# A change to a kernel

A Trainium2 kernel in raw Bass. Each change is traced through the code before it is run; then its result is given, and at the end why.

## The inputs

From the reference program:

~~~python
kernel_name = 'mk_gnn_preln_d2_gnn_r64_d87d3c'
~~~

The reference program's inputs, by name, type and shape:

~~~text
x: float32 [100000, 128]
src: int32 [25000]
dst: int32 [25000]
edge_attr_64: float32 [25000, 64]
L0_gnn_W1: float32 [384, 128]
L0_gnn_b1: float32 [128]
L0_gnn_W2: float32 [384, 128]
L0_gnn_b2: float32 [128]
L1_gnn_u: float32 [64, 64]
L1_gnn_w1: float32 [256, 256]
L1_gnn_b1: float32 [256]
L1_gnn_w2: float32 [256, 256]
L1_gnn_b2: float32 [256]
L1_gnn_w3: float32 [256, 128]
L1_gnn_b3: float32 [128]
~~~

## The kernel

This version passes the check below. Parts that the changes do not touch are left out, as marked.

~~~python
from contextlib import ExitStack
import concourse.bass as bass
from concourse import mybir
ALU = mybir.AluOpType
ACT = mybir.ActivationFunctionType
F32 = mybir.dt.float32
F32R = mybir.dt.float32r
BF16 = mybir.dt.bfloat16
F16 = mybir.dt.float16
I32 = mybir.dt.int32
P = 128
EPS = 1e-5
SLOPE = 0.01
def gnn_kernel(nc, x, src, dst, edge_attr, W1, b1, W2, b2, u, w1, b1m, w2, b2m, w3, b3, out):
    N, F = x.shape
    E, FA = edge_attr.shape
    H = w1.shape[1]
    HB = H // P
    ROW = F + FA
    T = 4
    BLK = T * P
    EG = 2 * P
    G = (E + EG - 1) // EG
    GS = 2 * EG
    STEPS = 2 * G
    assert F == P and 2 * FA == P and (STEPS - 1) * BLK < N <= STEPS * BLK and STEPS % 4 == 0
    TAIL = E - (G - 1) * EG
    HI = STEPS * T
    NK = HI * P
    assert N + EG <= NK
    DUMP = NK
    NR = NK + GS
    HALF = HI // 2
# ... lines 34 to 39 stand in the diff
    pre1 = nc.dram_tensor("pre1", (NR, F), F32, kind="Internal").ap()
    node1 = nc.dram_tensor("node1", (NR, ROW), F32, kind="Internal").ap()
    xdst = nc.dram_tensor("xdst", (G, P, 2, F), F32, kind="Internal").ap()
    y1 = nc.dram_tensor("y1", (N, F), F32, kind="Internal").ap()
    keyrow = nc.dram_tensor("keyrow", (G, GS), F32, kind="Internal").ap()
    hilorow = nc.dram_tensor("hilorow", (G, 2, GS), F16, kind="Internal").ap()
    with ExitStack() as ctx:
# ... lines 47 to 52 left out
        bank = [ctx.enter_context(nc.psum_tensor(f"bank{i}", [P, 512], F32)) for i in range(8)]
        ident = sb("ident", [P, P])
        later = sb("later", [P, GS])
# ... lines 56 to 59 left out
        b2s = sb("b2s", [P, F])
# ... lines 61 to 74 left out
        keys = sb("keys", [P, 2, 4, G])
# ... lines 76 to 89 left out
        index = sb("index", [P, 4, 4], I32)
# ... lines 91 to 95 left out
        blank = sb("blank", [P, FILL // P, ROW])
        with ExitStack() as stage:
            own = during(stage)
            zeros = own("zeros", [P, 8 * F])
            iota_hi = own("iota_hi", [P, HALF], F16)
            iota_lo = own("iota_lo", [P, 2 * P], F16)
            dumpi = own("dumpi", [P, 4], I32)
            digiti = own("digiti", [P, CH], I32)
            placei = own("placei", [P, P], I32)
            ids_int = own("ids_int", [G, 2, EG], I32)
            ids = own("ids", [G, GS])
            ids_part = own("ids_part", [G, 2, GS], I32)
            ids_hilo = own("ids_hilo", [G, 2, GS], F16)
            keyi = own("keyi", [P, 4 * G], I32)
            part = own("part", [P, 2, 4 * G], I32)
            hilo = own("hilo", [P, 2, 4, G])
            onehot_hi = own("onehot_hi", [P, 4, HALF], BF16)
            onehot_lo = own("onehot_lo", [P, 4, 2 * P], BF16)
# ... lines 114 to 127 stand in the diff
            table = own("table", [CW, 2, 2, CH, P], BF16)
            hilo_all = own("hilo_all", [P, 2, 2, GS], F16)
            upper = own("upper", [CW, 2, CH, GS], BF16)
            lower = own("lower", [P, GS])
# ... lines 132 to 141 left out
        s_w = sem("weights_loaded")
# ... lines 143 to 152 left out
        s_hilo, s_hilorow = sem("ids_split_in_two_digits"), sem("digit_rows_stored")
        s_onehot = sem("onehots_written")
        s_count = sem("onehots_counted")
        s_deg = sem("degrees_ready")
        s_degT = sem("degrees_transposed")
        s_tablehi, s_table = sem("degree_table_rounded"), sem("degree_table_ready")
# ... lines 159 to 161 left out
        s_blank, s_filled = sem("blank_rows_ready"), sem("sums_filled_with_blank_rows")
        a_load, a_store = ([sem(f"a_rows_{n}{q}") for q in range(4)] for n in ("loaded", "stored"))
        a_index = sem("a_index_ready")
        a_pick, a_keep = ([sem(f"a_end_rows_{n}{q}") for q in range(4)] for n in ("gathered", "kept"))
        a_stats, a_moments, a_spread, a_rstd = sem("a_stats"), sem("a_moments"), sem("a_spread"), sem("a_rstd")
        a_centred, a_T, a_hT = sem("a_rows_centred"), sem("a_transposed"), sem("a_hT_copied")
        a_prod, a_out = sem("a_products"), sem("a_rows_out")
        b_index, b_src = sem("b_end_index_ready"), [sem(f"b_src_rows_gathered{b}") for b in range(2)]
# ... lines 170 to 172 left out
        b_centred, b_spread, b_rstd = sem("b_end_rows_centred"), sem("b_spread"), sem("b_rstd")
# ... lines 174 to 184 left out
        c_keyall, c_attr = ([sem(f"c_{n}_loaded{b}") for b in range(2)] for n in ("keys", "edge_attr"))
# ... lines 186 to 202 left out
        def sweep(eng, n, step):
            step(0)
            with eng.Fori(1, n - 2) as j:
                step(j)
            for j in range(n - 2, n):
                step(j)
        class Step:
            def __init__(self, q, r):
                q, self.b = q + r // 4, r % 4
                self.k, self.turn, self.g, self.half = q * 4 + self.b, q + 1, q * 2 + self.b // 2, self.b % 2
                self.known = isinstance(q, int)
                self.exists = not self.known or 0 <= self.k < STEPS
# ... lines 215 to 228 stand in the diff
            return not isinstance(g, int) or g >= n
        def block_of(table, st):
            base = N - BLK if st.last else st.k * BLK
            return table[bass.ds(base, BLK), :].rearrange("(p t) f -> p t f", t=T)
        @block.sync
        def _(sp):
# ... lines 235 to 244 left out
            for k in range(3):
                load(Step(0, k))
            for dst_ap, src_ap in ((W1s[:], W1.rearrange("(c p) f -> p c f", p=P)),
                                   (W2s[:], W2.rearrange("(c p) f -> p c f", p=P)),
                                   (b2s[:], b2.rearrange("(a f) -> a f", a=1).to_broadcast([P, F])),
                                   (w1x[:], w1[0:F, :]), (w1a[0:FA, :], w1[F:ROW, :]), (w1a[FA:P, :], w1[F:ROW, :]),
                                   (w1u[:], w1[ROW:ROW + FA, :]),
# ... lines 252 to 254 left out
                                   (b3s[:], b3.rearrange("(a f) -> a f", a=1).to_broadcast([P, F]))):
                sp.dma_start(dst_ap, src_ap).then_inc(s_w, 16)
# ... lines 257 to 264 left out
            sp.dma_start(hilorow, ids_hilo[:]).then_inc(s_hilorow, 16)
            def tick(at):
                st = at(3)
                if st.exists:
                    sp.wait_ge(a_out, st.k + 1)
                    if st.last:
                        sp.wait_ge(a_store[st.b - 1], 16 * st.turn)
                    sp.dma_start(block_of(pre1, st), node_out[:, st.b, :, 0:F]).then_inc(a_store[st.b], 16)
                st = at(1)
                if st.exists:
                    sp.wait_ge(a_pick[st.b], 16 * st.turn)
                    sp.dma_start(xdst[bass.ds(st.g, 1), :, st.half, :].rearrange("g p f -> (g p) f"), picked[:, st.b, :])\
                        .then_inc(a_keep[st.b], 16)
# ... lines 278 to 286 stand in the diff
                        .then_inc(b_dst[b], 16)
                    if before(g, 2):
                        sp.wait_ge(b_upper, g - 1)
                        sp.wait_ge(b_lower, g - 1)
                    sp.dma_start(hilo_all[:, b], hilorow[bass.ds(g, 1)].to_broadcast([P, 2, GS])).then_inc(b_hilo[b], 16)
# ... lines 292 to 306 stand in the diff
            for b in range(2):
                sp.wait_ge(b_done[b], 64 * G // 2)
            def layer2():
                def loads(g, b, uses):
                    if before(g, 2):
                        sp.wait_ge(c_same, g - 1)
                    sp.dma_start(keyall[:, b, :], keyrow[bass.ds(g, 1), :].to_broadcast([P, GS])).then_inc(c_keyall[b], 16)
                    if before(g, 2):
                        sp.wait_ge(c_mm, g - 1)
                    if isinstance(g, int) and g == G - 1:
                        sp.dma_start(group_msg[:, b, 0, F:ROW], edge_attr[g * EG:g * EG + P, :]).then_inc(c_attr[b], 16)
                        sp.dma_start(group_msg[0:TAIL - P, b, 1, F:ROW], edge_attr[g * EG + P:E, :]).then_inc(c_attr[b], 16)
                    else:
                        for s in range(2):
                            sp.dma_start(group_msg[:, b, s, F:ROW], edge_attr[bass.ds(g * EG + s * P, P), :])\
                                .then_inc(c_attr[b], 16)
                    for i in range(2):
                        if before(g, 2):
                            sp.wait_ge(c_out, g * 2 + i - 3)
                        base = N - BLK if isinstance(g, int) and g == G - 1 and i == 1 else g * 2 * BLK + i * BLK
                        for tile, table in ((rows, pre1), (normed, x)):
                            sp.dma_start(tile[:, 2 * b + i, 0:T, :],
                                         table[bass.ds(base, BLK), :].rearrange("(p t) f -> p t f", t=T))\
# ... lines 330 to 339 left out
                def step(g, b, uses):
                    if not isinstance(g, int) or g + 1 < G:
                        loads(g + 1, 1 - b, uses + b)
                    stores(g, b, uses)
# ... lines 344 to 348 left out
            for q in range(4):
                sp.wait_ge(c_store[q], 16 * STEPS // 4)
            def load(st):
# ... lines 352 to 355 left out
                sp.dma_start(node_out[:, st.b, :, 0:ROW], rows1).then_inc(e_load[st.b], 16)
                sp.dma_start(node_out[:, st.b, :, ROW:F + P], rows1[:, :, F:ROW]).then_inc(e_load[st.b], 16)
            for k in range(2):
                load(Step(0, k))
            def tick(at):
                st = at(-2)
                if st.exists:
                    load(st)
                st = at(4)
                if st.exists:
                    sp.wait_ge(e_out, st.k + 1)
                    if st.last:
                        sp.wait_ge(e_store[st.b - 1], 16 * st.turn)
                    sp.dma_start(block_of(out, st), rows[:, st.b, 0:T, :]).then_inc(e_store[st.b], 16)
            ticks(sp, tick, 4)
            for b in range(4):
                sp.wait_ge(e_store[b], 16 * STEPS // 4)
        @block.gpsimd
        def _(pool):
            pool.iota(ids_int[:], pattern=[[0, 2], [1, EG]], base=N, channel_multiplier=0).then_inc(s_pads, 1)
            pool.memset(zeros[:], 0.0).then_inc(s_pool_const, 1)
            pool.memset(ident[:], 0.0).then_inc(s_pool_const, 1)
# ... lines 378 to 383 left out
            pool.iota(digiti[:], pattern=[[CW, CH]], base=0, channel_multiplier=1).then_inc(s_pool_const, 1)
# ... lines 385 to 388 left out
            pool.affine_select(out=ident[:], in_=ident[:], compare_op=ALU.not_equal, fill=1.0, base=0,
                               pattern=[[-1, P]], channel_multiplier=1).then_inc(s_pool_const, 1)
            pool.affine_select(out=later[:], in_=later[:], compare_op=ALU.is_gt, fill=0.0, base=0,
                               pattern=[[1, GS]], channel_multiplier=-1).then_inc(s_pool_const, 1)
# ... lines 393 to 395 left out
            def pick(st):
                b = st.b
                if st.after(4):
                    pool.wait_ge(a_keep[b], 16 * (st.turn - 1))
                    hold(pool)
                pool.tensor_copy(index[:, b, 3:4], keys[:, 0, st.half, bass.ds(st.g, 1)]).then_inc(a_index, 1)
                pool.wait_ge(a_index, st.k + 1)
                hold(pool)
                pool.indirect_dma_start(picked[:, b, :], None, x,
                                        bass.IndirectOffsetOnAxis(ap=index[:, b, 3:4], axis=0)).then_inc(a_pick[b], 16)
            pool.wait_ge(s_keys, 1)
            def tick(at):
# ... lines 408 to 427 stand in the diff
                    pool.wait_ge(b_copied, g + 1)
                    pool.wait_ge(b_repindex, g + 1)
                    if before(g, 1):
                        last = (uses - 1) if b == 0 else uses
                        pool.wait_ge(b_done[1 - b], last * 64)
                    hold(pool)
# ... lines 434 to 444 stand in the diff
                sweep(pool, G // 2, lambda j: [step(j * 2 + b, b, j + 1) for b in range(2)])
            def layer2():
                def gather_ends(g, b):
                    if before(g, 2):
                        pool.wait_ge(c_endT, g - 1)
                    pool.wait_ge(c_index, g + 1)
                    hold(pool)
                    for s in range(4):
                        pool.indirect_dma_start(ends[:, b, s, :], None, pre1,
                                                bass.IndirectOffsetOnAxis(ap=index[:, b, s:s + 1], axis=0))\
                            .then_inc(c_ends[b], 16)
                def step(g, b, uses):
                    if not isinstance(g, int) or g + 2 < G:
                        gather_ends(g + 2, b)
                    pool.wait_ge(c_copied, g + 1)
                    pool.wait_ge(c_repindex, g + 1)
                    if before(g, 1):
                        last = (uses - 1) if b == 0 else uses
                        pool.wait_ge(c_done[1 - b], last * 64)
                    hold(pool)
                    for s in range(4):
                        pool.indirect_dma_start(node1, bass.IndirectOffsetOnAxis(ap=rep_index[:, b, s:s + 1], axis=0),
                                                summed[:, b, s, :], None, compute_op=ALU.add).then_inc(c_done[b], 16)
# ... lines 468 to 470 left out
                sweep(pool, G // 2, lambda j: [step(j * 2 + b, b, j + 1) for b in range(2)])
# ... lines 472 to 479 left out
            def tick(at):
# ... lines 481 to 493 left out
                if st.exists:
                    for m in range(HB):
# ... lines 496 to 498 left out
                        pool.tensor_tensor(z1_lo[:, st.b % 2, m, :], z1[:, st.b % 2, m, :], z1_hi[:, st.b % 2, m, :].bitcast(F32),
                                           ALU.subtract).then_inc(e_z1lo, 1)
            ticks(pool, tick, 2)
        @block.scalar
        def _(act):
            act.wait_ge(s_keys, 1)
            act.wait_ge(s_eps, 1)
            def tick(at):
                st = at(1)
                if st.exists:
                    act.wait_ge(a_T, st.k + 1)
                    act.activation(hT[:, st.b].rearrange("p s f -> p (s f)"), bank[4 + st.b % 2][:], ACT.Relu).then_inc(a_hT, 1)
                st = at(0)
                if st.exists:
# ... lines 513 to 515 left out
                if st.exists:
                    act.wait_ge(a_prod, st.k + 1)
                    act.wait_ge(a_rstd, st.k + 1)
                    if st.after(4):
                        act.wait_ge(a_store[st.b], 16 * (st.turn - 1))
                    hold(act)
                    for s in range(T):
# ... lines 523 to 533 stand in the diff
                    act.wait_ge(b_negmean, g + 1)
                    if before(g, 2):
                        act.wait_ge(b_T, g - 1)
                    for s in range(4):
                        last = act.activation(normed[:, b, s, :], ends[:, b, s, :], ACT.Identity, bias=negmean[:, b, s:s + 1])
                    last.then_inc(b_centred, 1)
                    if not isinstance(g, int) or g + 2 < G:
                        act.wait_ge(b_src[b], 32 * uses)
                        hold(act)
                        src_index(g + 2, b)
                def transposed(g, b):
                    act.wait_ge(b_T, g + 1)
                    act.activation(hT[:, b].rearrange("p s f -> p (s f)"), bank[0][:], ACT.Relu).then_inc(b_hT, 1)
                def messages(g, b):
                    act.wait_ge(b_prod, g + 1)
                    act.wait_ge(b_scale, g + 1)
                    if before(g, 2):
                        act.wait_ge(b_mm, g - 1)
                    hold(act)
                    for s in range(4):
                        last = act.activation(group_msg[:, b, s, 0:F], bank[1][:, s * P:(s + 1) * P], ACT.Copy,
                                              scale=endscale[:, b, s:s + 1])
                    last.then_inc(b_msg, 1)
                def step(g, b, uses):
                    if not isinstance(g, int) or g + 1 < G:
                        transposed(g + 1, 1 - b)
                    if not isinstance(g, int) or g + 2 < G:
                        centre(g + 2, b, uses + 1)
                    act.wait_ge(b_mm, g + 1)
                    if before(g, 2):
                        act.wait_ge(b_done[b], 64 * (uses - 1))
                    for c in range(2):
                        last = act.activation(summed[:, b, 2 * c:2 * c + 2, 0:F],
                                              bank[4 + c][:].rearrange("p (s f) -> p s f", s=2)[:, :, 0:F],
                                              ACT.Copy)
# ... lines 569 to 585 stand in the diff
            act.wait_ge(s_bias, 48)
            def layer2():
                def end_index(g, b):
                    act.activation(index[:, b, :], keys[:, 0, :, bass.ds(g, 1)].rearrange("p s g -> p (s g)"), ACT.Copy)\
                        .then_inc(c_index, 1)
                def end_rows(g, b):
# ... lines 592 to 594 left out
                    if not isinstance(g, int) or g + 2 < G:
                        end_index(g + 2, b)
                def end_messages(g, b):
                    act.wait_ge(c_endmm, g + 1)
                    if before(g, 2):
                        act.wait_ge(c_mm, g - 1)
                    hold(act)
                    for s in range(4):
                        last = act.activation(group_msg[:, b, s, 0:F], bank[1][:, s * P:(s + 1) * P], ACT.Copy,
                                              scale=recip[:, s, bass.ds(g, 1)])
# ... lines 605 to 609 left out
                def step(g, b, uses):
                    follows = not isinstance(g, int) or g + 1 < G
                    if follows:
                        end_rows(g + 1, 1 - b)
                    node_rows(g, b, 0)
                    if follows:
                        end_messages(g + 1, 1 - b)
                    node_rows(g, b, 1)
# ... lines 618 to 629 left out
            def tick(at):
# ... lines 631 to 646 left out
                if st.exists:
                    act.wait_ge(e_T, st.k + 1)
                    act.activation(h_hi[:], bank[5][:], ACT.Relu).then_inc(e_hi, 1)
                    act.activation(a_parts[:], bank[6][:], ACT.Copy).then_inc(e_ahi, 1)
                st = at(2)
                if st.exists:
                    for m in range(HB):
# ... lines 654 to 656 left out
                        act.activation(z1_hi[:, st.b % 2, m, :], z1[:, st.b % 2, m, :], ACT.Copy).then_inc(e_z1hi, 1)
# ... lines 658 to 664 left out
        def _(dve):
# ... lines 666 to 675 left out
            dve.tensor_scalar(keys[:, 0].rearrange("p s g -> p (s g)"), kk, float(N - 1), None, ALU.min).then_inc(s_keys, 1)
# ... lines 677 to 689 left out
            def moments_of(st, s_stats, s_moments, n):
                dve.wait_ge(s_stats, st.k + 1)
                hold(dve)
# ... lines 693 to 698 left out
            def onehots(st, i):
                s = st.half + 2 * i
                if st.after(2):
                    dve.wait_ge(s_count, 2 * st.k + i - 3)
                dve.tensor_scalar(onehot_lo[:, s, :], iota_lo[:], hilo[:, 1, s, bass.ds(st.g, 1)], None, ALU.is_equal)
                dve.tensor_scalar(onehot_hi[:, s, :], iota_hi[:], hilo[:, 0, s, bass.ds(st.g, 1)], None, ALU.is_equal)\
                    .then_inc(s_onehot, 1)
            def tick(at):
                st, previous = at(0), at(1)
# ... lines 708 to 725 stand in the diff
                    dve.wait_ge(b_dst[b], 16 * uses)
                    for s in range(4):
                        last = dve.bn_stats(stats[:, b, s, :], ends[:, b, s, :])
                    last.then_inc(b_stats, 1)
                    dve.wait_ge(b_stats, g + 1)
                    if before(g, 2):
                        dve.wait_ge(b_spread, g - 1)
                        dve.wait_ge(b_centred, g - 1)
                    hold(dve)
                    for s in range(4):
                        last = dve.bn_aggr(moments[:, b, s, :], stats[:, b, s, :])
                    last.then_inc(b_moments, 1)
                def negated(g, b):
                    dve.wait_ge(b_moments, g + 1)
                    dve.tensor_scalar(negmean[:, b, :], moments[:, b, :, 0], -1.0, None, ALU.mult).then_inc(b_negmean, 1)
                def scales(g, b):
                    dve.wait_ge(b_spread, g + 1)
                    dve.reciprocal(rstd[:, b, :], spread[:, b, :]).then_inc(b_rstd, 1)
                    dve.wait_ge(b_deg, g + 1)
                    hold(dve)
                    rg = recip[:, :, bass.ds(g, 1)].rearrange("p s g -> p (s g)")
                    dve.reciprocal(rg, bank[3][:, 0:4]).then_inc(b_recip, 1)
                    dve.wait_ge(b_recip, g + 1)
                    dve.wait_ge(b_rstd, g + 1)
                    if before(g, 2):
                        dve.wait_ge(b_msg, g - 1)
                    dve.tensor_tensor(endscale[:, b, :], rg, rstd[:, b, :], ALU.mult).then_inc(b_scale, 1)
                def upper_digits(g, b, uses):
                    dve.wait_ge(b_hilo[b], 16 * uses)
                    if before(g, 2):
                        dve.wait_ge(b_looked, g - 1)
                    for r in range(CH):
                        last = dve.tensor_scalar(upper[:, b, r, :], hilo_all[0:CW, b, 0, :], digits[0:CW, r:r + 1], None, ALU.is_equal)
                    last.then_inc(b_upper, 1)
                def lower_digits(g, b):
                    dve.wait_ge(b_looked, g + 1)
                    if before(g, 1):
                        dve.wait_ge(b_deg, g)
                    dve.scalar_tensor_tensor(out=lower[:], in0=hilo_all[:, b, 1, :], scalar=digits[:, 0:1], in1=bank[2][:],
                                             op0=ALU.is_equal, op1=ALU.mult).then_inc(b_lower, 1)
                def repeated(g, b, uses):
# ... lines 767 to 773 left out
                    dve.tensor_tensor(todump[:, b, :], dumpcol[:], keys[:, 1, :, bass.ds(g, 1)].rearrange("p s g -> p (s g)"),
                                      ALU.subtract).then_inc(b_todump, 1)
# ... lines 776 to 780 left out
                def target(g, b, uses):
                    dve.wait_ge(b_todump, g + 1)
                    dve.wait_ge(b_repeats, g + 1)
                    dve.scalar_tensor_tensor(out=todump[:, b, :], in0=repeats[:, b, :], scalar=0.0, in1=todump[:, b, :],
                                             op0=ALU.is_gt, op1=ALU.mult).then_inc(b_moved, 1)
                    dve.wait_ge(b_moved, 2 * g + 1)
                    rk = repkey[:, :, bass.ds(g, 1)].rearrange("p s g -> p (s g)")
                    dve.tensor_tensor(rk, keys[:, 1, :, bass.ds(g, 1)].rearrange("p s g -> p (s g)"), todump[:, b, :], ALU.add)\
                        .then_inc(b_moved, 1)
                    if before(g, 2):
                        dve.wait_ge(b_done[b], 64 * (uses - 1))
                    dve.wait_ge(b_moved, 2 * g + 2)
                    dve.tensor_scalar(rep_index[:, b, :], rk, 0.0, None, ALU.add).then_inc(b_repindex, 1)
                def step(g, b, uses):
                    follows, second = (not isinstance(g, int) or g + n < G for n in (1, 2))
                    if second:
                        end_stats(g + 2, b, uses + 1)
                        negated(g + 2, b)
                    if follows:
                        scales(g + 1, 1 - b)
                    if second:
                        upper_digits(g + 2, b, uses + 1)
                    if follows:
                        repeated(g + 1, 1 - b, uses + b)
                    if second:
# ... lines 806 to 837 stand in the diff
            pairs = ((w1x, w1x_hi, w1x_lo), (w1a, w1a_hi, w1a_lo), (w2s, w2_hi, w2_lo))
            for w, hi, _ in pairs:
                dve.tensor_copy(hi[:], w[:]).then_inc(s_whi, 1)
            dve.wait_ge(s_whi, len(pairs))
            for w, hi, lo in pairs:
                dve.tensor_tensor(lo[:], w[:], hi[:].bitcast(F32), ALU.subtract).then_inc(s_split, 1)
# ... lines 844 to 849 left out
            def layer2():
                def same_as(g, b, uses):
                    dve.wait_ge(c_keyall[b], 16 * uses)
                    if before(g, 2):
                        dve.wait_ge(c_mm, g - 1)
                    for s in range(4):
                        last = dve.tensor_scalar(same[:, b, s, s * P:GS], keyall[:, b, s * P:GS],
                                                 keys[:, 1, s, bass.ds(g, 1)], None, ALU.is_equal)
                    last.then_inc(c_same, 1)
                def node_rows(g, b, uses, i):
# ... lines 860 to 862 left out
                    if before(g, 2):
# ... lines 864 to 866 left out
                def step(g, b, uses):
                    if not isinstance(g, int) or g + 1 < G:
                        same_as(g + 1, 1 - b, uses + b)
                    if before(g, 2):
                        dve.wait_ge(c_done[b], 64 * (uses - 1))
                    dve.tensor_scalar(rep_index[:, b, :], repkey[:, :, bass.ds(g, 1)].rearrange("p s g -> p (s g)"), 0.0, None,
                                      ALU.add).then_inc(c_repindex, 1)
                    dve.wait_ge(c_mm, g + 1)
                    for c in range(2):
                        last = dve.tensor_copy(summed[:, b, 2 * c:2 * c + 2, :],
                                               bank[6 + c][:].rearrange("p (s f) -> p s f", s=2)[:, :, 0:ROW])
                    last.then_inc(c_copied, 1)
                    for i in range(2):
                        node_rows(g, b, uses, i)
# ... lines 881 to 888 left out
            def tick(at):
# ... lines 890 to 932 left out
        def _(pe):
# ... lines 934 to 939 left out
            pe.wait_ge(s_w, 16 * 11)
            def dense_products(st):
                pe.wait_ge(a_hT, st.k + 1)
                if st.after(2):
                    pe.wait_ge(a_out, st.k - 1)
# ... lines 945 to 948 left out
            def dense_transposes(st):
                pe.wait_ge(a_centred, st.k + 1)
                if st.after(2):
                    pe.wait_ge(a_hT, st.k - 1)
                for s in range(T):
                    last = pe.transpose(bank[4 + st.b % 2][:, s * P:(s + 1) * P], normed[:, st.b, s, :], ident[:])
                last.then_inc(a_T, 1)
            def count(st):
                for i in range(2):
                    s = st.half + 2 * i
                    pe.wait_ge(s_onehot, 2 * st.k + i + 1)
                    for h in range(2):
                        last = pe.matmul(bank[2 * i + h][:, 0:HALF], onehot_lo[:, s, h * P:(h + 1) * P], onehot_hi[:, s, :],
                                         start=(st.known and st.k == 0), stop=st.last)
                    last.then_inc(s_count, 1)
            def tick(at):
                if at(2).exists:
# ... lines 966 to 973 stand in the diff
                    if before(g, 1):
                        pe.wait_ge(b_lower, g)
                    for c in range(2):
                        for r in range(CH):
                            for i in range(2):
                                last = pe.matmul(bank[2][:, c * EG:(c + 1) * EG], table[:, c, i, r, :],
                                                 upper[:, b, r, c * EG:(c + 1) * EG],
                                                 start=(r + i == 0), stop=(r == CH - 1 and i == 1))
                    last.then_inc(b_looked, 1)
                def degrees(g):
                    pe.wait_ge(b_lower, g + 1)
                    if before(g, 1):
# ... lines 986 to 989 left out
                def spread_keys(g, b, uses):
                    pe.wait_ge(b_rows[b], 16 * uses)
                    if before(g, 1):
                        pe.wait_ge(b_same, g)
                    pe.matmul(bank[6][:], places[:], digit_rows[:, b, :], start=True, stop=True).then_inc(b_keys, 1)
                def transposes(g, b):
                    pe.wait_ge(b_centred, g + 1)
                    if before(g, 1):
# ... lines 998 to 1001 left out
                def products(g, b):
                    pe.wait_ge(b_hT, g + 1)
                    if before(g, 1):
# ... lines 1005 to 1008 left out
                def sums(g, b):
                    pe.wait_ge(b_same, g + 1)
                    pe.wait_ge(b_msg, g + 1)
                    if before(g, 1):
                        pe.wait_ge(b_copied, g)
                    for i in range(4):
                        for j in range(i + 1):
                            o = bank[4 + i // 2][:, (i % 2) * 256:(i % 2) * 256 + F]
                            last = pe.matmul(o, same[:, b, j, i * P:(i + 1) * P], group_msg[:, b, j, 0:F],
                                             start=(j == 0), stop=(j == i))
                    last.then_inc(b_mm, 1)
                def step(g, b, uses):
                    follows, second = (not isinstance(g, int) or g + n < G for n in (1, 2))
                    if follows:
                        transposes(g + 1, 1 - b)
                        spread_keys(g + 1, 1 - b, uses + b)
                        degrees(g + 1)
                    sums(g, b)
                    if follows:
# ... lines 1028 to 1048 stand in the diff
                def end_transposes(g, b, uses):
                    pe.wait_ge(c_ends[b], 64 * uses)
                    if before(g, 1):
                        pe.wait_ge(c_endhT, g)
                    for s in range(4):
                        last = pe.transpose(bank[0][:, s * P:(s + 1) * P], ends[:, b, s, :], ident[:])
                    last.then_inc(c_endT, 1)
                def end_products(g, b):
                    pe.wait_ge(c_endhT, g + 1)
                    if before(g, 1):
# ... lines 1059 to 1063 left out
                def sums(g, b, uses):
# ... lines 1065 to 1067 left out
                    if before(g, 1):
                        pe.wait_ge(c_copied, g)
                    for i in range(4):
                        for j in range(i + 1):
                            w = ROW if j < 2 else F
                            o = bank[6 + i // 2][:, (i % 2) * 256:(i % 2) * 256 + w]
                            last = pe.matmul(o, same[:, b, j, i * P:(i + 1) * P], group_msg[:, b, j, 0:w],
# ... lines 1075 to 1091 left out
                def step(g, b, uses):
                    follows = not isinstance(g, int) or g + 1 < G
                    sums(g, b, uses)
                    if follows:
                        end_transposes(g + 1, 1 - b, uses + b)
                    node_transposes(g, b, uses, 0)
                    if follows:
                        end_products(g + 1, 1 - b)
                    node_transposes(g, b, uses, 1)
                    for i in range(2):
                        node_products(g, b, i)
# ... lines 1103 to 1114 left out
            pe.wait_ge(c_out, STEPS)
            def tick(at):
# ... lines 1117 to 1183 left out
~~~

## The check

Each version is built for the chip and then run in the instruction-level simulator with its race detector on. The run must end, and the outputs must be finite and agree with the reference within bounds. A version can fail by a data race, a semaphore race, a deadlock, NaN or inf, wrong values, a read of memory that it has not written, or a refusal by the build. The simulator fills memory that was never written with NaN and refuses most reads of bytes that still belong to an earlier tile. The race detector takes semaphore waits and drains, with what follows from them, as order. Queue order serves between TensorE's matmuls and transposes, except in the row-tile case below; on another engine it does not order a compute instruction's write after an earlier compute instruction's read, whatever the distance. It also counts as data races, when nothing orders them, two engines on one PSUM bank and 32-partition quadrant, reads included; two matmuls from different row tiles of one tiling mode into one bank and quadrant; and two Pool instructions in which different Q7 cores both read or both write the same 16 partitions, the cores being counted from each operand's start partition. A wait on an engine's compute instruction covers its earlier compute instructions. Most reads of SBUF or PSUM bytes last written under another tensor's name are refused, padding included.

## Change 1, to the kernel above

~~~diff
--- before.py
+++ after.py
@@ -34,6 +34,7 @@
     assert (NR - N) % 8 == 0 and (NR - N) // 8 <= P and NR % (4 * P) == 0
     FILL = 2 * BLK
     assert G * FILL + GS == NR and FILL % P == 0 and GS % P == 0
+    LEAD = 8
     CH = 7
     CW = HI // CH
     assert CW * CH == HI and CW <= P and HALF <= 512
@@ -114,14 +115,14 @@
             picked = own("picked", [P, 4, F])
         with ExitStack() as stage:
             own = during(stage)
-            group_msg = own("group_msg", [P, 2, 4, ROW])
-            keyall = own("keyall", [P, 2, GS])
             same = own("same", [P, 2, 4, GS])
             masked = own("masked", [P, 4, GS])
+            group_msg = own("group_msg", [P, 2, 4, ROW])
+            summed = own("summed", [P, 2, 4, ROW])
+            keyall = own("keyall", [P, 2, GS])
             repeats = own("repeats", [P, 2, 4])
             todump = own("todump", [P, 2, 4])
             rep_index = own("rep_index", [P, 2, 4], I32)
-            summed = own("summed", [P, 2, 4, ROW])
             ends = own("ends", [P, 2, 4, F])
             endsT = own("endsT", [P, 2, 4, P])
             degree = own("degree", [P, 2, HI])
@@ -215,14 +216,28 @@
                 self.last = self.known and self.k == STEPS - 1
             def after(self, n):
                 return not self.known or self.k >= n
-        def ticks(eng, tick, lag):
+        def ticks(eng, tick, lag, lead=0):
             for t in range(8):
                 tick(lambda n, t=t: Step(0, t - n))
-            with eng.Fori(2, STEPS // 4 - 1) as q:
+            end = STEPS // 4 - 1 - lead // 4
+            with eng.Fori(2, end) as q:
                 for t in range(4):
                     tick(lambda n, t=t: Step(q, t - n))
-            for t in range(4 + lag):
-                tick(lambda n, t=t: Step(STEPS // 4 - 1, t - n))
+            for t in range(4 + lead + lag):
+                tick(lambda n, t=t: Step(end, t - n))
+        def matched(at, half):
+            st = at(0)
+            if st.known and st.k < LEAD:
+                return [(Step(0, 2 * st.k + half), i) for i in range(2)]
+            return [(at(-LEAD), half)] if at(-LEAD).exists else []
+        def counted(at):
+            st = at(0)
+            if st.known and st.k < LEAD:
+                return [Step(0, c) for c in range(max(2 * st.k - 2, 0), 2 * st.k + (st.k == LEAD - 1))]
+            return [at(1 - LEAD)] if at(1 - LEAD).exists else []
+        def now(at, k):
+            st = at(0)
+            return st.known and st.k == k
         def hold(eng):
             eng.sem_inc(passed[eng.engine], 1)
         def before(g, n):
@@ -278,9 +293,13 @@
                 st = at(-3)
                 if st.exists:
                     load(st)
-            ticks(sp, tick, 3)
-            def layer1():
-                def loads(g, b, uses):
+                if now(at, LEAD - 1):
+                    sp.wait_ge(s_hilorow, 16)
+                    for q in range(4):
+                        sp.wait_ge(a_keep[q], 16)
+                    for g in range(2):
+                        loads(g, g, 1)
+            def loads(g, b, uses):
                     if before(g, 2):
                         sp.wait_ge(b_centred, g - 1)
                     sp.dma_start(ends[:, b, 2:4, :], xdst[bass.ds(g, 1)].rearrange("g p s f -> (g p) s f"))\
@@ -292,15 +311,18 @@
                     if before(g, 2):
                         sp.wait_ge(b_keys, g - 1)
                     sp.dma_start(digit_rows[0:2, b, :], hilorow[bass.ds(g, 1)].rearrange("g d m -> (g d) m")).then_inc(b_rows[b], 16)
+            ticks(sp, tick, 3)
+            def layer1():
+                def step(g, b, uses):
                     sp.dma_start(node1[bass.ds(g * FILL, FILL), :].rearrange("(r p) f -> p r f", p=P), blank[:])\
                         .then_inc(s_filled, 16)
-                sp.wait_ge(s_count, 2 * STEPS)
-                sp.wait_ge(s_hilorow, 16)
+                    if not isinstance(g, int) or g + 2 < G:
+                        loads(g + 2, b, uses + 1)
                 sp.wait_ge(s_keyrow, 16)
                 sp.wait_ge(s_blank, 2)
                 for q in range(4):
                     sp.wait_ge(a_keep[q], 16 * STEPS // 4)
-                sweep(sp, G // 2, lambda j: [loads(j * 2 + b, b, j + 1) for b in range(2)])
+                sweep(sp, G // 2, lambda j: [step(j * 2 + b, b, j + 1) for b in range(2)])
                 sp.dma_start(node1[G * FILL:NR, :].rearrange("(r p) f -> p r f", p=P), blank[:, 0:GS // P, :])\
                     .then_inc(s_filled, 16)
             layer1()
@@ -408,20 +430,23 @@
                 st = at(0)
                 if st.exists:
                     pick(st)
+                if now(at, LEAD - 1):
+                    for g in range(2):
+                        gather_src(g, g)
+                    pool.wait_ge(s_w, 16 * 11)
+                    pool.memset(blank[:, :, F:ROW], 0.0).then_inc(s_blank, 1)
+                    pool.tensor_copy(blank[:, :, 0:F], b2s[:].unsqueeze(1).to_broadcast([P, FILL // P, F])).then_inc(s_blank, 1)
+            def gather_src(g, b):
+                pool.wait_ge(b_index, g + 1)
+                if before(g, 2):
+                    pool.wait_ge(b_centred, g - 1)
+                hold(pool)
+                for s in range(2):
+                    pool.indirect_dma_start(ends[:, b, s, :], None, x,
+                                            bass.IndirectOffsetOnAxis(ap=index[:, b, s:s + 1], axis=0))\
+                        .then_inc(b_src[b], 16)
             ticks(pool, tick, 0)
-            pool.wait_ge(s_w, 16 * 11)
-            pool.memset(blank[:, :, F:ROW], 0.0).then_inc(s_blank, 1)
-            pool.tensor_copy(blank[:, :, 0:F], b2s[:].unsqueeze(1).to_broadcast([P, FILL // P, F])).then_inc(s_blank, 1)
             def layer1():
-                def gather_src(g, b):
-                    pool.wait_ge(b_index, g + 1)
-                    if before(g, 2):
-                        pool.wait_ge(b_centred, g - 1)
-                    hold(pool)
-                    for s in range(2):
-                        pool.indirect_dma_start(ends[:, b, s, :], None, x,
-                                                bass.IndirectOffsetOnAxis(ap=index[:, b, s:s + 1], axis=0))\
-                            .then_inc(b_src[b], 16)
                 def step(g, b, uses):
                     if not isinstance(g, int) or g + 3 < G:
                         gather_src(g + 3, 1 - b)
@@ -434,11 +459,7 @@
                     for s in range(4):
                         pool.indirect_dma_start(pre1, bass.IndirectOffsetOnAxis(ap=rep_index[:, b, s:s + 1], axis=0),
                                                 summed[:, b, s, 0:F], None, compute_op=ALU.add).then_inc(b_done[b], 16)
-                pool.wait_ge(s_count, 2 * STEPS)
-                for q in range(4):
-                    pool.wait_ge(a_keep[q], 16 * STEPS // 4)
-                for g in range(3):
-                    gather_src(g, g % 2)
+                gather_src(2, 0)
                 for q in range(4):
                     pool.wait_ge(a_store[q], 16 * STEPS // 4)
                 pool.wait_ge(s_zeroed, 16)
@@ -523,11 +544,20 @@
                         last = act.activation(node_out[:, st.b, s, 0:F], bank[6 + st.b % 2][:, s * P:(s + 1) * P], ACT.Copy,
                                               scale=rstd[:, st.b, s:s + 1])
                     last.then_inc(a_out, 1)
-            ticks(act, tick, 2)
+                if now(at, STEPS - LEAD + 3):
+                    for c in range(2):
+                        act.wait_ge(s_degT, c + 1)
+                        act.activation(table[:, c, 0, 0:4, :], bank[2 * c][0:CW, :].rearrange("p (c f) -> p c f", f=P), ACT.Copy)
+                        act.activation(table[:, c, 0, 4:CH, :],
+                                       bank[2 * c + 1][0:CW, 0:(CH - 4) * P].rearrange("p (c f) -> p c f", f=P), ACT.Copy)\
+                            .then_inc(s_tablehi, 1)
+            def src_index(g, b):
+                act.activation(index[:, b, 0:2], keys[:, 0, 2:4, bass.ds(g, 1)].rearrange("p s g -> p (s g)"), ACT.Copy)\
+                    .then_inc(b_index, 1)
+            for g in range(2):
+                src_index(g, g)
+            ticks(act, tick, 2, LEAD)
             def layer1():
-                def src_index(g, b):
-                    act.activation(index[:, b, 0:2], keys[:, 0, 2:4, bass.ds(g, 1)].rearrange("p s g -> p (s g)"), ACT.Copy)\
-                        .then_inc(b_index, 1)
                 def centre(g, b, uses):
                     act.wait_ge(b_moments, g + 1)
                     act.activation(spread[:, b, :], moments[:, b, :, 1], ACT.Sqrt, bias=eps[:, 0:1]).then_inc(b_spread, 1)
@@ -569,17 +599,11 @@
                     last.then_inc(b_copied, 1)
                     if not isinstance(g, int) or g + 1 < G:
                         messages(g + 1, 1 - b)
-                for g in range(2):
-                    src_index(g, g)
-                for c in range(2):
-                    act.wait_ge(s_degT, c + 1)
-                    act.activation(table[:, c, 0, 0:4, :], bank[4 + 2 * c][0:CW, :].rearrange("p (c f) -> p c f", f=P), ACT.Copy)
-                    act.activation(table[:, c, 0, 4:CH, :],
-                                   bank[5 + 2 * c][0:CW, 0:(CH - 4) * P].rearrange("p (c f) -> p c f", f=P), ACT.Copy)\
-                        .then_inc(s_tablehi, 1)
                 centre(0, 0, 1)
+                transposed(0, 0)
                 centre(1, 1, 1)
-                transposed(0, 0)
+                for q in range(4):
+                    act.wait_ge(a_keep[q], 16 * STEPS // 4)
                 messages(0, 0)
                 sweep(act, G // 2, lambda j: [step(j * 2 + b, b, j + 1) for b in range(2)])
             layer1()
@@ -708,18 +732,35 @@
                 if st.exists:
                     dve.wait_ge(a_load[st.b], 16 * st.turn)
                     stats_of(st, a_stats, T, lambda b, s: rows[:, b, s, :])
-                    onehots(st, 0)
+                    for c, i in matched(at, 0):
+                        onehots(c, i)
                     moments_of(st, a_stats, a_moments, T)
                 if previous.exists:
                     rstd_of(previous, a_spread, a_rstd, T)
                 if st.exists:
-                    onehots(st, 1)
+                    for c, i in matched(at, 1):
+                        onehots(c, i)
                     dve.wait_ge(a_moments, st.k + 1)
                     if st.after(4):
                         dve.wait_ge(a_T, st.k - 3)
                     dve.tensor_tensor(normed[:, st.b], rows[:, st.b], moments[:, st.b, :, 0:1].to_broadcast([P, T, F]),
                                       ALU.subtract).then_inc(a_centred, 1)
-            ticks(dve, tick, 1)
+                if now(at, STEPS - LEAD + 1):
+                    dve.wait_ge(s_count, 2 * STEPS)
+                    for c in range(2):
+                        blocks = degree[:, c].rearrange("p (h l) -> p l h", l=2)
+                        for h in range(2):
+                            last = dve.tensor_copy(blocks[:, h, :], bank[2 * c + h][:, 0:HALF])
+                        last.then_inc(s_deg, 1)
+                if now(at, STEPS - LEAD + 4):
+                    for c in range(2):
+                        dve.wait_ge(s_tablehi, c + 1)
+                        dve.tensor_tensor(table[:, c, 1, 0:4, :], bank[2 * c][0:CW, :].rearrange("p (c f) -> p c f", f=P),
+                                          table[:, c, 0, 0:4, :], ALU.subtract)
+                        dve.tensor_tensor(table[:, c, 1, 4:CH, :],
+                                          bank[2 * c + 1][0:CW, 0:(CH - 4) * P].rearrange("p (c f) -> p c f", f=P),
+                                          table[:, c, 0, 4:CH, :], ALU.subtract).then_inc(s_table, 1)
+            ticks(dve, tick, 1, LEAD)
             def layer1():
                 def end_stats(g, b, uses):
                     dve.wait_ge(b_src[b], 32 * uses)
@@ -806,32 +847,20 @@
                         lower_digits(g + 2, b)
                     if follows:
                         target(g + 1, 1 - b, uses + b)
-                dve.wait_ge(s_count, 2 * STEPS)
-                for c in range(2):
-                    blocks = degree[:, c].rearrange("p (h l) -> p l h", l=2)
-                    for h in range(2):
-                        last = dve.tensor_copy(blocks[:, h, :], bank[2 * c + h][:, 0:HALF])
-                    last.then_inc(s_deg, 1)
-                for g in range(2):
-                    end_stats(g, g, 1)
-                    negated(g, g)
+                end_stats(0, 0, 1)
+                negated(0, 0)
                 upper_digits(0, 0, 1)
-                for c in range(2):
-                    dve.wait_ge(s_tablehi, c + 1)
-                    dve.tensor_tensor(table[:, c, 1, 0:4, :], bank[4 + 2 * c][0:CW, :].rearrange("p (c f) -> p c f", f=P),
-                                      table[:, c, 0, 0:4, :], ALU.subtract)
-                    dve.tensor_tensor(table[:, c, 1, 4:CH, :],
-                                      bank[5 + 2 * c][0:CW, 0:(CH - 4) * P].rearrange("p (c f) -> p c f", f=P),
-                                      table[:, c, 0, 4:CH, :], ALU.subtract).then_inc(s_table, 1)
-                dve.wait_ge(s_table, 2)
+                end_stats(1, 1, 1)
+                negated(1, 1)
+                lower_digits(0, 0)
+                scales(0, 0)
+                dve.wait_ge(a_out, STEPS)
                 dve.tensor_copy(bank[7][:], later[:]).then_inc(s_masks, 1)
-                upper_digits(1, 1, 1)
-                lower_digits(0, 0)
                 dve.wait_ge(s_masks, 1)
                 repeated(0, 0, 1)
-                scales(0, 0)
+                upper_digits(1, 1, 1)
+                target(0, 0, 1)
                 lower_digits(1, 1)
-                target(0, 0, 1)
                 sweep(dve, G // 2, lambda j: [step(j * 2 + b, b, j + 1) for b in range(2)])
             layer1()
             dve.wait_ge(s_w, 16 * 11)
@@ -966,8 +995,16 @@
                     dense_products(at(2))
                 if at(1).exists:
                     dense_transposes(at(1))
-                    count(at(1))
-            ticks(pe, tick, 2)
+                for c in counted(at):
+                    count(c)
+                if now(at, STEPS - LEAD + 2):
+                    for c in range(2):
+                        pe.wait_ge(s_deg, 2)
+                        for r in range(CH):
+                            last = pe.transpose(bank[2 * c + r // 4][0:CW, (r % 4) * P:(r % 4 + 1) * P],
+                                                degree[:, c, r * CW:(r + 1) * CW], ident[:])
+                        last.then_inc(s_degT, 1)
+            ticks(pe, tick, 2, LEAD)
             def layer1():
                 def look_up(g, b):
                     pe.wait_ge(b_upper, g + 1)
@@ -1028,21 +1065,13 @@
                         products(g + 1, 1 - b)
                     if second:
                         look_up(g + 2, b)
-                for c in range(2):
-                    pe.wait_ge(s_deg, c + 1)
-                    if c == 0:
-                        pe.wait_ge(a_hT, STEPS)
-                        pe.wait_ge(a_out, STEPS)
-                    for r in range(CH):
-                        last = pe.transpose(bank[4 + 2 * c + r // 4][0:CW, (r % 4) * P:(r % 4 + 1) * P],
-                                            degree[:, c, r * CW:(r + 1) * CW], ident[:])
-                    last.then_inc(s_degT, 1)
+                pe.wait_ge(s_table, 2)
+                look_up(0, 0)
                 transposes(0, 0)
-                pe.wait_ge(s_table, 2)
-                spread_keys(0, 0, 1)
-                look_up(0, 0)
                 degrees(0)
                 products(0, 0)
+                pe.wait_ge(a_out, STEPS)
+                spread_keys(0, 0, 1)
                 look_up(1, 1)
                 sweep(pe, G // 2, lambda j: [step(j * 2 + b, b, j + 1) for b in range(2)])
             def layer2():
~~~

### Trace

1. Hunks in diff order.
- `LEAD = 8`.
- Stage-two layout: `same`, `masked`, `group_msg`, `summed`, `keyall` now come first.
- `ticks` gains `lead`; new `matched`, `counted`, `now`.
- SP: `loads(0)`, `loads(1)` run in tick 7; later loads run two groups ahead in `step`; the `s_count` wait is gone and `s_keyrow` comes later.
- Pool: `gather_src(0)`, `gather_src(1)` and `blank` run in tick 7; `s_count` and `a_keep` waits are gone.
- ACT: `src_index` before the ticks, the table's high half in tick STEPS-5, prologue reordered, `a_keep` waits added.
- DVE: one-hots run ahead, `degree` copied in tick STEPS-7, table's low half in tick STEPS-4, prologue reordered.
- PE: counting ahead, degree transposes into banks 0 to 3 instead of 4 to 7, prologue reordered.

2. Sizes. The asserts need HI = 4*STEPS divisible by 7 and STEPS divisible by 4. STEPS = 196 (G = 98, HI = 784, CW = 112, HALF = 392) fits them and is used as the worked case. `end` = 49-1-2 = 46. The loop covers k = 8..183; the tail covers 184 to 195+lag. The largest chunk in the loop is 183+8 = 191, and tail steps have known k, so `exists` cuts at 196. `now` values 189 to 192 fall in the unrolled tail on ACT, DVE and PE, all given LEAD. SP and Pool use only k = 7, unrolled too.

3. Is every chunk produced and counted once? DVE tick k<8 makes chunks 2k and 2k+1, so 0..15; tick 8 makes 16, tick 187 makes 195. PE tick 0 counts none, tick 1 counts 0,1, tick 6 counts 10,11, tick 7 counts 12,13,14, tick 8 counts 15, tick 188 counts 195. `start` is true at chunk 0 and `stop` at 195. The sequence is gapless and ordered, so `s_onehot` and `s_count` formulas hold.

4. Can the ahead-running one-hots deadlock? Chunk 2 in DVE tick 1 waits `s_count` 1; PE tick 1 counts chunk 0 after `dense_transposes(0)`, which needs `a_centred` 1 from DVE tick 0. Chunk 14 needs chunk 12, counted in PE tick 7 ahead of chunk 14; chunk 16 i=0 needs `s_count` 29, chunk 14's first increment. PE tick k never needs DVE tick k except for chunk 14, whose one-hots precede DVE's next block. It proceeds.

5. Degree path. DVE tick 189 waits `s_count` 392, met by PE tick 188, then reads banks 0..3. PE tick 190 does `pe.wait_ge(s_deg, 2)` before overwriting them. ACT tick 191 waits `s_degT`, DVE tick 192 waits `s_tablehi` c+1. While DVE reads banks 0,1 ACT may read 2,3: different banks. Each waiter's producer is in an earlier tick. Transposes fill 4*128 columns in one bank and 3*128 in the next, with 112 partitions, as the readers take. Closed.

6. Do layer-1 PE writes meet those readers? `pe.wait_ge(s_table, 2)` stands before `look_up(0, 0)` (bank 2), `transposes` (bank 0), `degrees` (bank 3) and `products` (bank 1). `s_table` 2 follows DVE's reads and, through `s_tablehi`, ACT's. Bank 6 and bank 7 are guarded by `a_out, STEPS` on PE and DVE.

7. Prologue cycle test. DVE `lower_digits(0)` needs `b_looked` 1, from PE's first call. `scales(0)` needs `b_deg`, after `transposes(0)`, which needs ACT's `centre(0)`; that needs `b_moments` and `b_negmean`, both already issued by DVE. PE `products(0)` needs `b_hT`, and ACT now does `transposed(0, 0)` before `centre(1, 1, 1)`. PE then reaches `spread_keys(0)`, freeing DVE's repeat work; the waits inside `repeated` are left out. PE `look_up(1)` needs `b_upper` 2, which DVE reaches after that. No cycle is visible.

8. Small buffers shared by the dense phase and layer 1. `moments[:, 0]` was last read by DVE in step 192. DVE's last `rstd_of` depends on ACT's spread of step 195; ACT's tick there follows a wait on `a_T` 195, hence `a_centred` 195. So steps 192 and 193 are ordered. `rstd[:, 0]` is written in `scales` after `b_spread`, an ACT instruction after all of ACT's scaled outputs. `hT` is rewritten after ACT's `a_prod` waits.

9. Early SP loads. At tick 7 SP waits `a_keep[q]` 16. Could step 4's keep supply part of the 16 on `a_keep[0]`? `pick(4)` waits `a_keep[0]` 16, and its keep waits `a_pick[0]` 32, so step 0's increment is complete first. Groups 0 and 1 need steps 0..3 exactly. `hilorow` is covered by `s_hilorow`. Later groups follow the full `a_keep` waits. `loads(g+2)` waits `b_centred` g+1, the previous user of the slot.

10. Early Pool work. `b_index` 1 and 2 come from ACT before its ticks, after `s_keys`. Columns 0:2 of `index` are disjoint from column 3 used by `pick`. `b2s` is covered by `s_w` 176. Group 2 waits `b_index` 3 and `b_centred` 1.

11. Overlay. Stage one totals about 31.3 KB per partition up to `picked`. `same` 16384, `masked` 8192, `group_msg` 6144, `summed` 6144, `keyall` 4096 give 40960 before `repeats`. So `ends`, `degree`, `table`, `hilo_all`, `upper` lie above all stage-one bytes. That lets them be written during the ticks.

12. `picked` at about 29.2 to 31.3 KB meets `group_msg` and `summed`, both written by ACT in layer 1 after the new `a_keep` waits. The one-hots meet `masked` and `group_msg`; DVE waits `s_count` 392 and ACT's `b_prod` follows PE's counts.

13. `same` now covers offsets 0 to 16384: `zeros`, `ids` and `ids_hilo`. Do the DMAs that read those finish before DVE's first write? `ids_hilo` does, by `s_hilorow` before `loads`. For `keyrow` the printed `s_keyrow` wait now follows the two early loads, so that chain no longer reaches groups 0 and 1. Its issue and source are in lines left out, and so is the store of `zeros`. Before the change `group_msg` lay over `zeros` with no printed `s_zeroed` wait ahead of ACT, and that version passes. This place stays open, not a shown fault.

14. Forecast. Counting, banks, waits and early buffers close. The riskiest new access is DVE's first `same` write over bytes of the early stores; no printed line fully closes it, though `s_hilorow` closes part. The riskiest access that does close is PE's transposes into the count banks, by `pe.wait_ge(s_deg, 2)`. A pass is likelier than not, with a data race on the overlay as the alternative.

Verdict before the run: it passes the check (chance of passing: 62 in 100).

### Result

The version passed the check.

## Why change 1 passed

A near version deadlocked:

~~~text
DeadlockException: Deadlock detected!
simulate(): machine quiescent with 14 timeline(s) still parked — deadlock:
  The program has branches, so an instruction said to be still to come may never run.
  Core 0: DVE is stuck at I-3556 (TensorTensor, kernel.py:758): degree_table_rounded (Sem117) is 0 and must be >= 1. Nothing found on this core adds to it.
  Core 0: PE is stuck at I-5532 (EventSemaphore, just before kernel.py:983): a_rows_centred (Sem145) is 193 and must be >= 194. DVE I-3576 (TensorTensor, kernel.py:746) would add 1, but com
~~~

From that version to this one:

~~~diff
--- before.py
+++ after.py
@@ -557,5 +557,5 @@
             for g in range(2):
                 src_index(g, g)
-            ticks(act, tick, 2)
+            ticks(act, tick, 2, LEAD)
             def layer1():
                 def centre(g, b, uses):
~~~

The change places the degree-table work inside ticks through `now(at, k)`, which demands `st.known`. A block aimed at a tick inside `Fori` is therefore never emitted. With STEPS = 196, the ACT block at `STEPS - LEAD + 3` is tick 191. `ticks(act, tick, 2, LEAD)` gives `end` = 49 - 1 - 2 = 46, so the loop covers ticks 8 to 183 and tick 191 is unrolled.

The near version has `ticks(act, tick, 2)`: `end` is 48 and the loop covers 8 to 191. Tick 191 is then symbolic, `now` is false, and ACT emits neither the `table` writes nor `.then_inc(s_tablehi, 1)`. The message fits: DVE's TensorTensor waits for `degree_table_rounded`, which is 0, and "Nothing found on this core adds to it". DVE is in tick 192, just after its `a_centred` increment, so `a_rows_centred` is 193. PE's tick 194 transposes step 193 and needs 194, which DVE's later subtract would add.

The deciding rule comes from the code. In the passing version the chain runs DVE 189, PE 190, ACT 191, DVE 192, each in an unrolled tick.

On a chip. No chip run of this version is shown, and a pass in the simulator leaves that open.

The trace in hindsight. Step 2 decided it: it put `now` values 189 to 192 "in the unrolled tail on ACT, DVE and PE, all given LEAD", which is exactly the line the near version lacks. Step 5 then closed the chain between those ticks. The recount agrees: loop 8 to 183, `s_count` 392, `s_w` 176, 40960 bytes before `repeats`, and stage one 31260 bytes.

Step 13 left the overlay of `same` on the early stores open. The pass settles that the checker saw no race there, but the lines that issue the stores of `zeros` and `keyrow` are not printed. Step 7 (waits inside `repeated`) and step 8 (ACT's spread) also rest partly on left-out lines. The race that step 14 kept as the alternative did not occur.

To carry over. When work is hung on one tick of a partly unrolled loop through a test that needs a build-time index, compute each engine's unrolled range and check that the tick lies in it. Otherwise the block, with its semaphore increment, silently disappears.
